# A change to a kernel

A Trainium2 kernel in raw Bass. Each change is traced through the code before it is run; then its result is given, and at the end why.

## The inputs

From the reference program:

~~~python
kernel_name = 'mk_gnn_resnorm_d4_gnn_r8_f93c7e'
~~~

The reference program's inputs, by name, type and shape:

~~~text
x: float32 [6250, 128]
src: int32 [106250]
dst: int32 [106250]
edge_type_40: int32 [106250]
L0_gnn_rFeatures: float32 [40, 128]
L0_gnn_relation_weights: float32 [40, 128, 128]
L0_gnn_loop_weight: float32 [128, 128]
L1_gnn_W: float32 [128, 256]
L1_gnn_att_src: float32 [4, 64]
L1_gnn_att_dst: float32 [4, 64]
L1_gnn_bias: float32 [256]
L1_gnn_fc_w: float32 [256, 128]
L1_gnn_fc_b: float32 [128]
L2_gnn_W_proj: float32 [128, 128]
L2_gnn_score_src: float32 [1, 4, 32]
L2_gnn_score_tgt: float32 [1, 4, 32]
L2_gnn_W_skip: float32 [128, 128]
L2_gnn_bias: float32 [128]
~~~

## The kernel

This version passes the check below. Parts that the changes do not touch are left out, as marked.

~~~python
import concourse.bass as bass
from concourse import mybir
from contextlib import ExitStack
fp32 = mybir.dt.float32
bf16 = mybir.dt.bfloat16
i32 = mybir.dt.int32
u8 = mybir.dt.uint8
ALU = mybir.AluOpType
ACT = mybir.ActivationFunctionType
AX = mybir.AxisListType
DVE_ENGINE = [mybir.EngineType.DVE]
PE_ENGINE = [mybir.EngineType.PE]
P = 128
D = 128
# ... lines 15 to 23 left out
NTP = NT + 1
NP = NTP * P
LAST = N - (NT - 1) * P
EJ = -(-E // P)
ELAST = E - (P - 1) * EJ
SU = 16
EJP = -(-EJ // SU) * SU
NCH = -(-(EJ + NT) // 16) * 16
CQ = 4
NQ = NCH // CQ
RING = 4
SLOTS = P * NCH
# ... lines 36 to 39 left out
def sweep(eng, stages, tiles=None, count=NQ, straight=False):
# ... lines 41 to 55 left out
    if straight:
# ... lines 57 to 63 left out
def gnn_resnorm_kernel(nc, x_in, src_in, dst_in, type_in, rfeat, relw, loopw,
# ... lines 65 to 67 left out
    with ctx:
        def sb(name, shape, dt, where=ctx):
            return where.enter_context(nc.sbuf_tensor(name, shape, dt))
        def sem(name, where=None):
            if where is None:
                return ctx.enter_context(nc.semaphore(name))
            where.sems.append(nc.alloc_semaphore(name))
            return where.sems[-1]
        class Phase(ExitStack):
            def __init__(self):
                super().__init__()
                self.sems = []
            def __exit__(self, *exc):
                if self.sems and exc[0] is None:
                    nc.clear_and_free_semaphores(self.sems)
                    nc.all_engine_barrier()
                return super().__exit__(*exc)
        s_tick = sem("waits_taken")
        ps = ctx.enter_context(nc.psum_tensor("ps", [P, 8, 512], fp32))
# ... lines 87 to 89 left out
        k1_tab = nc.dram_tensor("k1_tab", [P, NCH, HEADS * F1 + HEADS], fp32, kind="Internal").ap()
        x3_tab = nc.dram_tensor("x3_tab", [NP, D], fp32, kind="Internal").ap()
        zo_tab = nc.dram_tensor("zo_tab", [P, NCH, ZW], fp32, kind="Internal").ap()
        hb_tab = nc.dram_tensor("hb_tab", [P, NCH, 2 * P], u8, kind="Internal").ap()
        rec_tab = nc.dram_tensor("rec_tab", [SLOTS + P * EJP, 4], i32, kind="Internal").ap()
        dl_tab = nc.dram_tensor("dl_tab", [NCH, P], bf16, kind="Internal").ap()
        x_sb = sb("x_sb", [P, NTP, D], fp32)
        ident = sb("ident", [P, P], fp32)
        ident_b = sb("ident_b", [P, P], bf16)
        lane = sb("lane", [P, P], fp32)
        part = sb("part", [P, 1], fp32)
        src_row = sb("src_row", [P, NCH], i32)
        chunk_tile = sb("chunk_tile", [1, NCH], i32)
        pair_tile = sb("pair_tile", [1, NPAIR], i32)
        pair_at = sb("pair_at", [1, NPAIR], i32)
        pair_ok = sb("pair_ok", [P, NPAIR, 2], fp32)
        early = ctx.enter_context(ExitStack())
        y_row = sb("y_row", [P, NCH], i32, early)
        dl_f = sb("dl_f", [P, NCH], fp32, early)
        with Phase() as ph:
# ... lines 110 to 118 left out
            row_i = sb("row_i", [P, EJP], i32, ph)
            pay = sb("pay", [P, EJP, 4], i32, ph)
# ... lines 121 to 126 left out
            src_e = sb("src_e", [P, EJP], i32, ph)
            dst_e = sb("dst_e", [P, EJP], i32, ph)
            typ_e = sb("typ_e", [P, EJP], i32, ph)
# ... lines 130 to 133 left out
            tmp_i = sb("tmp_i", [P, EJP], i32, ph)
# ... lines 135 to 141 left out
            nch_i = sb("nch_i", [P, NT], i32, ph)
            ends = sb("ends", [P, NT], fp32, ph)
            end_col = sb("end_col", [NT, 1], fp32, ph)
            chunk_no = sb("chunk_no", [NT, NCH], fp32, ph)
            past = sb("past", [NT, NCH], fp32, ph)
            npr_f = sb("npr_f", [P, NT], fp32, ph)
            npr_i = sb("npr_i", [P, NT], i32, ph)
# ... lines 149 to 186 left out
            s_y = sem("y_products", ph)
# ... lines 188 to 199 left out
            with nc.Block() as block:
                @block.sync
                def _(sp):
# ... lines 203 to 213 left out
                    for c in range(2):
                        sp.dma_start(rec_tab[0:SLOTS, :].rearrange("(p c) w -> p c w", p=P)
                                     [:, c * (NCH // 2):(c + 1) * (NCH // 2), :],
                                     pay[:, 0:NCH // 2, :]).then_inc(s_blank, 16)
# ... lines 218 to 235 left out
                def _(pool):
                    nc.gpsimd.iota(lane[:], pattern=[[1, P]], base=0, channel_multiplier=0,
# ... lines 238 to 242 left out
                    nc.gpsimd.iota(chunk_no[:], pattern=[[1, NCH]], base=0, channel_multiplier=0,
                                   allow_small_or_imprecise_dtypes=True).then_inc(s_iota, 1)
                    pool.wait_ge(s_blank, 32)
                    for j in range(EJ):
# ... lines 247 to 250 left out
                        nc.gpsimd.indirect_dma_start(
                            out=rec_tab, out_offset=bass.IndirectOffsetOnAxis(ap=row_i[:, j:j + 1], axis=0),
# ... lines 253 to 255 left out
                def _(dve):
# ... lines 257 to 266 left out
                    v.memset(pay[:, 0:NCH // 2, 1:2], NT * P).then_inc(s_blank_made, 1)
                    v.memset(pay[:, 0:NCH // 2, 2:3], -1).then_inc(s_blank_made, 1)
# ... lines 269 to 280 left out
                    link(v.tensor_scalar(tri[:], lane[:], part[:, 0:1], None, ALU.is_gt))
                    v.nop().then_inc(s_id, 1)
                    link(v.tensor_scalar(ident[:], lane[:], part[:, 0:1], None, ALU.is_equal))
                    v.nop().then_inc(s_id, 1)
                    link(v.tensor_copy(ident_b[:], ident[:]))
# ... lines 286 to 314 left out
                    def rows(a, b):
# ... lines 316 to 321 left out
                        link(v.scalar_tensor_tensor(out=rank[:, w], in0=tmp_f[:, w], scalar=float(NCH),
                                                    in1=rank[:, w], op0=ALU.mult, op1=ALU.add))
                        link(v.tensor_scalar(tmp_f[:, w], tile_b[:, w], float(NT), None, ALU.is_ge))
                        link(v.scalar_tensor_tensor(out=tmp_f[:, w], in0=own_row[:, w], scalar=float(SLOTS),
# ... lines 326 to 347 left out
                    rows(0, CUT)
# ... lines 349 to 358 left out
                    rows(CUT, EJP)
# ... lines 360 to 363 left out
                    for c in range(2):
                        h = slice(c * NCH // 2, (c + 1) * NCH // 2)
                        dve.wait_ge(s_tile, c + 1)
                        link(v.tensor_copy(chunk_tile[0:1, h], ps[0:1, 4 + c, 0:NCH // 2]))
# ... lines 368 to 386 left out
                    link(v.tensor_scalar(pair_at[:], pair_tmp[:], float(NCH - 2), None, ALU.min))
# ... lines 388 to 391 left out
                    for m in range(GROUPS):
                        dve.wait_ge(s_y, m + 1)
# ... lines 394 to 400 left out
                def _(act):
                    for t in range(NA):
                        act.wait_ge(s_hot, t + 1)
                        if t:
                            act.wait_ge(s_cnt_a, t)
                        nc.scalar.activation(junk[:], eq[:, t, :], ACT.Copy, accum_out=cnt[:, t:t + 1])\
                          .then_inc(s_cnt_a, 1)
                    for m in range(XG):
                        a, b = 4 * m, min(4 * m + 4, NTP)
                        act.wait_ge(s_xtp, m + 1)
                        nc.scalar.activation(x_t[:, a * P:b * P], ps[:, 6 + m % 2, 0:(b - a) * P], ACT.Copy)\
                          .then_inc(s_xt, 1)
                @block.tensor
                def _(pe):
# ... lines 415 to 422 left out
                    for m in range(XG):
# ... lines 424 to 426 left out
                        for t in range(a, b):
                            last = nc.tensor.transpose(ps[:, 6 + m % 2, (t - a) * P:(t - a + 1) * P],
                                                       x_sb[:, t, :], ident[:])
# ... lines 430 to 435 left out
                    for c in range(2):
                        nc.tensor.matmul(ps[0:1, 4 + c, 0:NCH // 2], onesf[0:NT, 0:1],
                                         past[:, c * NCH // 2:(c + 1) * NCH // 2], start=True, stop=True)\
# ... lines 439 to 444 left out
                    nc.tensor.matmul(ps[0:1, 7, 0:NPAIR], onesf[0:NT, 0:1], pair_past[:, 0:NPAIR],
                                     start=True, stop=True)
                    nc.tensor.matmul(ps[:, 0, 0:NPAIR + 1], odd_rows[:], pair_past[:], start=True, stop=True)\
                      .then_inc(s_pt, 1)
                    pe.wait_ge(s_free, 1)
                    pe.wait_ge(s_w, 48)
                    for m in range(GROUPS):
                        if m >= 2:
                            pe.wait_ge(s_yc, m - 1)
                        for k in range(UN):
                            t, g = divmod(UN * m + k, GRP)
# ... lines 456 to 498 stand in the diff
                    pool.wait_ge(s_free, q - (RING - 1))
                for c in range(CQ):
                    nc.gpsimd.indirect_dma_start(
                        out=ring[:, s, c, 0:width], out_offset=None, in_=table,
                        in_offset=bass.IndirectOffsetOnAxis(ap=rows[:, q * CQ + c:q * CQ + c + 1], axis=0))\
                      .then_inc(s_gath[s], 16)
            return gather
        def gathered(q, s):
            if isinstance(q, int):
                return (q // RING + 1) * 16 * CQ
# ... lines 509 to 540 left out
        lane_ps = ps[:, 7, 0:P]
# ... lines 542 to 545 left out
        def hot_quad(q, out_ap, op=ALU.is_equal):
            return nc.vector.tensor_tensor(
                out_ap, lane_ps.unsqueeze(1).broadcast_to([P, CQ, P]),
                dl_f[:, bass.ds(q * CQ, CQ)].unsqueeze(2).broadcast_to([P, CQ, P]), op)
# ... lines 550 to 584 left out
        acc = sb("acc", [P, NTP, HEADS * F1 + HEADS], fp32, acc0)
        with Phase() as ph:
            W = D + 1
            ring = sb("ring_0", [P, RING, CQ, W], fp32, ph)
            hots = sb("hots_0", [P, RING, CQ, P], fp32, ph)
            dl_b = sb("dl_b_0", [P, RING, CQ * P], bf16, ph)
            bytes_0 = sb("hot_bytes_0", [P, RING, CQ, 2 * P], u8, ph)
            s_byt = sem("hot_bytes_made_0", ph)
            s_bst = [sem(f"hot_bytes_stored_0_{s}", ph) for s in range(RING)]
            s_ini = sem("acc_cleared_0", ph)
            s_gath = [sem(f"gathered_0_{s}", ph) for s in range(RING)]
            s_hot = sem("hot_0", ph)
# ... lines 597 to 607 stand in the diff
                        sp.dma_start(dl_b[:, s, :], dl_tab.rearrange("(q c) e -> q (c e)", c=CQ)[bass.ds(q, 1), :]
                                     .broadcast_to([P, CQ * P])).then_inc(s_dl[s], 16)
                    def keep_bytes(q, s):
                        sp.wait_ge(s_byt, q * 2 + 2)
                        sp.dma_start(zo_tab[:, bass.ds(q * CQ, CQ), D:ZW], bytes_0[:, s].bitcast(fp32))\
                          .then_inc(s_bst[s], 16)
                        sp.dma_start(hb_tab[:, bass.ds(q * CQ, CQ), :], bytes_0[:, s]).then_inc(s_bst[s], 16)
                    sweep(sp, [(2, targets), (0, keep_bytes)], straight=True)
                    for s in range(RING):
# ... lines 617 to 630 stand in the diff
                            dve.wait_ge(s_sum, q - (RING - 1))
                        hot_quad(q, hots[:, s]).then_inc(s_hot, 1)
                    def hot_bytes(q, s):
                        dve.wait_ge(s_dl[s], loaded(q, s))
                        if not isinstance(q, int) or q >= RING:
                            dve.wait_ge(s_bst[s], 2 * (loaded(q, s) - 16))
                        nc.vector.tensor_scalar(bytes_0[:, s, :, 0:P],
                                                dl_b[:, s, :].rearrange("p (c e) -> p c e", e=P),
                                                part[:, 0:1], None, ALU.is_equal).then_inc(s_byt, 1)
                        hot_quad(q, bytes_0[:, s, :, P:2 * P]).then_inc(s_byt, 1)
                    tiles = TilesAhead(DVE_ENGINE)
                    def add(q, s):
                        dve.wait_ge(s_sum, q + 1)
                        if not isinstance(q, int) or q >= 1:
                            dve.wait_ge(s_acc, q * CQ)
                        for c in range(CQ):
                            a = acc[:, bass.ds(tiles[q, c], 1), 0:W].rearrange("p t w -> p (t w)")
                            ins = nc.vector.tensor_tensor(a, sum_of(s, c), a, ALU.add)
                            ins.then_inc(s_acc, 1)
                            if c < CQ - 1:
                                dve.wait_ge(s_acc, q * CQ + (c + 1))
                    sweep(dve, [(1, hot), (0, add), (0, hot_bytes),
# ... lines 653 to 658 stand in the diff
                        if not isinstance(q, int) or q >= 2:
                            pe.wait_ge(s_acc, (q - 1) * CQ)
                        for c in range(CQ):
                            last = nc.tensor.matmul(sum_of(s, c), hots[:, s, c, :], ring[:, s, c, :],
                                                    start=True, stop=True)
                        last.then_inc(s_sum, 1)
                    sweep(pe, [(0, total)], straight=True)
        def split_bf16(link, exact, parts, rest):
            v = nc.vector
            link(v.tensor_copy(parts(0), exact))
            link(v.tensor_tensor(rest, exact, parts(0), ALU.subtract))
# ... lines 670 to 676 left out
        def dense_layer(name, ph, first, k, f, fc_in, fc_b, h_b, w_in, s_in, d_in, skip_in, skip_b,
# ... lines 678 to 681 left out
            RS = 3
            turn_a, made_a, turn_b = ((0, 1), (2, 3), (4, 5)) if first else ((0, 1, 2, 3), (4, 5), (6, 7))
            made_b = (6, 7, 0, 1, 2, 3) if first else (0, 1, 2, 3, 4, 5)
            feats = acc[:, :, 0:k * D]
# ... lines 686 to 691 left out
            rows = sb(f"rows_{name}", [P, RS, 4, hf + 2 * HEADS], fp32, ph)
# ... lines 693 to 715 left out
            s_c = sem(f"products_added_{name}", ph)
# ... lines 717 to 730 left out
            with nc.Block() as block:
                @block.sync
                def _(sp):
# ... lines 734 to 745 left out
                    for g, (a, b) in enumerate(FOURS):
                        sp.wait_ge(s_rows, b)
                        sp.dma_start(tab[:, a:b, 0:hf + HEADS], rows[:, g % RS, 0:b - a, 0:hf + HEADS])\
# ... lines 749 to 757 left out
                def _(dve):
                    v = nc.vector
                    link = linker(dve, s_l)
                    if first:
                        v.tensor_scalar(den[:, :, 0], acc[:, :, D], 1.0, None, ALU.max).then_inc(s_deg, 1)
                        dve.wait_ge(s_fc, 16)
                        v.tensor_tensor(fc[:, 0, :], fc[:, 0, :], ident[:], ALU.add).then_inc(s_wr, 1)
                        dve.wait_ge(s_rt, 1)
                        link(v.reciprocal(den[:], den[:]))
                    else:
                        link(v.reciprocal(den[:], acc[:, :, k * D:k * D + HEADS]))
                    for a, b in PIECES:
                        if first:
                            v.tensor_tensor(feats[:, a:b, :], acc[:, a:b, 0:D],
                                            den[:, a:b, :].broadcast_to([P, b - a, D]), ALU.mult).then_inc(s_h, 1)
                        else:
                            v.tensor_tensor(feats[:, a:b, :].rearrange("p t (h f) -> p t h f", h=HEADS),
                                            acc[:, a:b, 0:k * D].rearrange("p t (h f) -> p t h f", h=HEADS),
# ... lines 776 to 784 left out
                    def add(g):
# ... lines 786 to 788 left out
                        if first:
                            v.scalar_tensor_tensor(out=x_sb[:, a:b, :], in0=made, scalar=0.0, in1=x_sb[:, a:b, :],
                                                   op0=ALU.max, op1=ALU.add).then_inc(s_c, 1)
                        else:
                            v.tensor_tensor(x_sb[:, a:b, :], made, x_sb[:, a:b, :], ALU.add).then_inc(s_c, 1)
                    def centre(p):
                        a, b = PIECES[p]
                        dve.wait_ge(s_c, NG if p == 2 else 4 * p + 4)
# ... lines 797 to 814 left out
                    def read(g):
# ... lines 816 to 820 left out
                        for t in range(a, b):
# ... lines 822 to 825 left out
                            if t == NT and not first:
                                v.memset(rows[:, r, t - a, hf:hf + HEADS], -BIG)
                                v.tensor_copy(rows[:, r, t - a, hf + HEADS:], made[:, hf + HEADS:hf + 2 * HEADS])
                                v.tensor_copy(rows[:, r, t - a, 0:hf], made[:, 0:hf]).then_inc(s_rows, 1)
                            else:
                                v.tensor_copy(rows[:, r, t - a, :], made[:, 0:hf + 2 * HEADS]).then_inc(s_rows, 1)
# ... lines 832 to 856 left out
                def _(pool):
                    for g, (a, b) in enumerate(FOURS):
                        pool.wait_ge(s_rows, b)
                        if first:
                            nc.gpsimd.tensor_copy(a_src[:, a:b, :], rows[:, g % RS, 0:b - a, hf:hf + HEADS])
                        nc.gpsimd.tensor_copy(a_dst[:, a:b, :], rows[:, g % RS, 0:b - a, hf + HEADS:])\
                          .then_inc(s_as, 1)
# ... lines 864 to 915 left out
                def _(pe):
                    def turn(g):
# ... lines 918 to 921 left out
                        for n in range(k):
                            for t in range(a, b):
                                last = nc.tensor.transpose(ps[:, turn_a[g % 2 * k + n], (t - a) * P:(t - a + 1) * P],
                                                           feats[:, t, n * P:(n + 1) * P], ident[:])
                        last.then_inc(s_ta, 1)
                    def product(g):
                        a, b = FOURS[g]
                        pe.wait_ge(s_sa, k * (g + 1))
                        if g >= 2:
                            pe.wait_ge(s_c, g - 1)
# ... lines 932 to 937 left out
                    def x_turn(g):
# ... lines 939 to 942 left out
                        for t in range(a, b):
                            last = nc.tensor.transpose(ps[:, turn_b[g % 2], (t - a) * P:(t - a + 1) * P],
                                                       x_sb[:, t, :], ident[:])
# ... lines 946 to 965 left out
                    pe.wait_ge(s_c, NG)
# ... lines 967 to 970 left out
        def source_maximum(name, f, t_tab, keep_tab, most):
            W = HEADS * f + HEADS
            RW = W + SPLIT_W
            HP = 3 * HEADS
            with Phase() as ph:
                ring = sb(f"ring_{name}", [P, RING, CQ, RW], fp32, ph)
# ... lines 977 to 986 left out
                s_ini = sem(f"constants_{name}", ph)
# ... lines 988 to 999 left out
                with nc.Block() as block:
                    @block.sync
                    def _(sp):
                        def keep(q, s):
                            sp.wait_ge(s_gath[s], gathered(q, s))
                            sp.dma_start(keep_tab[:, bass.ds(q * CQ, CQ), :],
                                         ring[:, s, :, 0:W]).then_inc(s_keep[s], 16)
                        sweep(sp, [(0, keep)], straight=True)
                        for s in range(RING):
                            sp.wait_ge(s_keep[s], NQ // RING * 16)
                    @block.gpsimd
                    def _(pool):
                        nc.gpsimd.iota(place_no[:], pattern=[[HP, CQ], [1, HEADS]], base=0, channel_multiplier=0,
                                       allow_small_or_imprecise_dtypes=True).then_inc(s_no, 1)
                        def gather(q, s):
                            if q >= RING:
                                pool.wait_ge(s_pack, q - (RING - 1))
                                pool.wait_ge(s_keep[s], loaded(q, s) - 16)
                                pool.sem_inc(s_tick, 1)
                            for c in range(CQ):
                                nc.gpsimd.indirect_dma_start(
                                    out=ring[:, s, c, :], out_offset=None, in_=t_tab,
                                    in_offset=bass.IndirectOffsetOnAxis(
                                        ap=src_row[:, q * CQ + c:q * CQ + c + 1], axis=0))\
                                  .then_inc(s_gath[s], 16)
                        sweep(pool, [(0, gather)], straight=True)
                    @block.vector
                    def _(dve):
# ... lines 1028 to 1030 left out
                        link(v.tensor_copy(lane_ps, lane[:]))
# ... lines 1032 to 1037 left out
                        v.tensor_copy(pick[:], pick_1[:].unsqueeze(2).broadcast_to([CQ * HP, CQ * HEADS, P]))\
                         .then_inc(s_ini, 1)
                        v.tensor_scalar(far[:], ident[:].unsqueeze(1).broadcast_to([P, HEADS, P]), -BIG, None,
                                        ALU.mult).then_inc(s_ini, 1)
# ... lines 1042 to 1060 left out
                        sweep(dve, [(0, reduce(0)), (0, reduce(1)), (0, top(0)), (0, reduce(2)), (0, top(1)),
                                    (0, reduce(3)), (0, top(2)), (2, other), (0, tiles.ahead),
                                    (0, top(3))], straight=True)
                    @block.scalar
                    def _(act):
                        def pack(q, s):
                            act.wait_ge(s_gath[s], gathered(q, s))
                            if not isinstance(q, int) or q >= RING:
                                act.wait_ge(s_turn, q - (RING - 1))
                            nc.scalar.activation(parts[:, s, :].rearrange("p (c w) -> p c w", w=HP),
                                                 ring[:, s].bitcast(bf16)[:, :, 2 * W:2 * RW], ACT.Copy)\
                              .then_inc(s_pack, 1)
                        def line(q, s):
                            act.wait_ge(s_turn, q + 1)
                            if not isinstance(q, int) or q >= RING:
                                act.wait_ge(s_spread, (q - RING) * CQ + CQ)
                            nc.scalar.activation(lines[:, s, :], turned(s), ACT.Copy).then_inc(s_line, 1)
                        sweep(act, [(2, pack), (1, line)], straight=True)
                    @block.tensor
                    def _(pe):
                        pe.wait_ge(s_ini, 2)
# ... lines 1082 to 1100 left out
                        sweep(pe, [(1, turn), (0, spread)], straight=True)
        def target_rows(name, ph, a_src, a_dst, most, exp_n, own):
# ... lines 1103 to 1107 left out
            with nc.Block() as block:
                @block.vector
                def _(dve):
                    v = nc.vector
                    link = linker(dve, s_l)
                    link(v.tensor_copy(both[:, :, 0:HEADS], a_dst[:]))
                    link(v.tensor_tensor(most[:], most[:], a_src[:], ALU.max))
                    link(v.tensor_tensor(own[:], a_src[:], a_dst[:], ALU.add))
                    link(v.scalar_tensor_tensor(out=own[:], in0=own[:], scalar=0.2, in1=own[:],
                                                op0=ALU.mult, op1=ALU.max))
                    link(v.tensor_tensor(most[:], most[:], a_dst[:], ALU.add))
                    m = both[:, :, HEADS:2 * HEADS]
                    link(v.scalar_tensor_tensor(out=m, in0=most[:], scalar=0.2, in1=most[:],
                                                op0=ALU.mult, op1=ALU.max))
                    v.tensor_tensor(own[:], own[:], m, ALU.subtract).then_inc(s_m, 1)
                    split_bf16(link, both[:], lambda k: exp_n[:, :, k, :], rest[:])
                @block.scalar
                def _(act):
                    act.wait_ge(s_m, 1)
                    nc.scalar.activation(own[:], own[:], ACT.Exp).then_inc(s_g, 1)
        def attend_pairs(name, f, t_tab, keep_tab, exp_n, own):
            hf = HEADS * f
            W = hf + HEADS
            HW = 3 * 2 * HEADS
            OP = 4
            NO = NPAIR // OP
            OC = 2 * OP
            ZR, HR, WR, MS = 4, 8, 2, 3
            HB_AHEAD = 2
            with Phase() as ph:
                ring = sb(f"ring_{name}", [P, ZR, OP, 2, W], fp32, ph)
                hb = sb(f"hot_bytes_{name}", [P, HR, OP, 2, 2 * P], u8, ph)
                msg = sb(f"msg_{name}", [P, MS, OC, W], fp32, ph)
# ... lines 1141 to 1144 left out
                s_ini = sem(f"acc_begun_{name}", ph)
# ... lines 1146 to 1162 left out
                def rows_of(g):
                    return ring[:, g % ZR].rearrange("p a c w -> p (a c) w")
# ... lines 1165 to 1173 left out
                with nc.Block() as block:
                    @block.sync
                    def _(sp):
# ... lines 1177 to 1182 left out
                        def rows_in(g):
                            if g >= ZR:
                                sp.wait_ge(s_msg, g - ZR + 1)
                            for a in range(OP):
                                sp.dma_start(ring[:, g % ZR, a], keep_tab[:, bass.ds(places[g // 4][g % 4 * OP + a], 2), :])\
                                  .then_inc(s_row[g % ZR], 16)
                        places = {}
                        for g in range(-HB_AHEAD, NO):
                            if g + HB_AHEAD < NO:
                                if (g + HB_AHEAD) % 4 == 0:
                                    b = (g + HB_AHEAD) // 4
                                    places.pop(b - 2, None)
                                    places[b] = registers([mybir.EngineType.SP], pair_at, b * 4, NCH - 2)
                                bytes_in(g + HB_AHEAD)
                            if g == 2:
                                sp.dma_start(acc[:, :, 0:W], t_tab[:, 0:W].rearrange("(t p) w -> p t w", p=P))\
# ... lines 1199 to 1202 left out
                    def _(pool):
                        for g in range(NO):
                            pool.wait_ge(s_e, g + 1)
                            if g >= MS:
                                pool.wait_ge(s_sum, (g - MS + 1) * OP)
                            nc.gpsimd.tensor_tensor(
                                msg[:, g % MS, :, 0:hf].rearrange("p c (h f) -> p c h f", f=f),
                                rows_of(g)[:, :, 0:hf].rearrange("p c (h f) -> p c h f", f=f),
                                msg[:, g % MS, :, hf:W].unsqueeze(3).broadcast_to([P, OC, HEADS, f]), ALU.mult)\
                              .then_inc(s_msg, 1)
                    @block.vector
                    def _(dve):
                        v = nc.vector
                        v.tensor_scalar(most_ok[:], pair_ok[:].rearrange("p a c -> p (a c)"), -1.0, BIG,
                                        ALU.add, ALU.mult).then_inc(s_ini, 1)
                        dve.wait_ge(s_ini, 1)
# ... lines 1219 to 1225 left out
                        def score_sum(g):
                            dve.wait_ge(s_row[g % ZR], loaded_pairs(g, ZR))
                            dve.wait_ge(s_s, 6 * g + 1)
                            v.tensor_tensor(score_of(g), sent_part(g, 0), rows_of(g)[:, :, hf:W], ALU.add)\
# ... lines 1230 to 1244 left out
                        def begin():
                            dve.wait_ge(s_own, 16)
                            a = acc[:, :, 0:hf].rearrange("p t (h f) -> p t h f", f=f)
                            v.tensor_tensor(a, a, own[:].unsqueeze(3).broadcast_to([P, NTP, HEADS, f]), ALU.mult)\
                             .then_inc(s_ini, 1)
                            v.tensor_copy(acc[:, :, hf:W], own[:]).then_inc(s_ini, 1)
                            dve.wait_ge(s_ini, 3)
                        def add(g, a):
# ... lines 1253 to 1255 left out
                            t = acc[:, bass.ds(tiles[g % 4 * OP + a], 1), 0:W].rearrange("p t w -> p (t w)")
                            v.tensor_tensor(t, ps[:, a, 0:W], t, ALU.add).then_inc(s_acc, 1)
# ... lines 1258 to 1285 left out
                    def _(act):
# ... lines 1287 to 1291 left out
                        def exponential(g):
# ... lines 1293 to 1295 left out
                            nc.scalar.activation(msg[:, g % MS, :, hf:W], score_of(g), ACT.Exp).then_inc(s_e, 1)
# ... lines 1297 to 1308 left out
                    def _(pe):
# ... lines 1310 to 1319 left out
                        def total(g):
                            pe.wait_ge(s_msg, g + 1)
                            pe.wait_ge(s_hot, g + 1)
                            for a in range(OP):
                                if g >= 1:
                                    pe.wait_ge(s_acc, (g - 1) * OP + a + 1)
                                for c in range(2):
                                    last = nc.tensor.matmul(ps[:, a, 0:W], hots[:, g % WR, 2 * a + c, :],
# ... lines 1328 to 1338 left out
        def attend_batches(name, f, t_tab, a_dst, last_neg, top_neg):
            hf = HEADS * f
            W = hf + HEADS
            HW = 3 * HEADS
            BC = 16
            NB = NCH // BC
            ZR, HR, WR, NR = 3, 3, 2, 4
            GROUPS = ((0, 3), (3, 6), (6, 9), (9, 12), (12, 14), (14, 16))
            NG = len(GROUPS)
            with Phase() as ph:
                ring = sb(f"ring_{name}", [P, ZR, BC, W], fp32, ph)
                msg = sb(f"msg_{name}", [P, WR, BC, W], fp32, ph)
# ... lines 1351 to 1363 left out
                s_ini = sem(f"targets_split_{name}", ph)
# ... lines 1365 to 1382 left out
                def sums(c):
                    bank, at = (c // 3, c % 3) if c < 12 else (4 + (c - 12) // 2, c % 2)
                    return ps[:, bank, at * W:(at + 1) * W]
# ... lines 1386 to 1397 left out
                with nc.Block() as block:
                    @block.sync
                    def _(sp):
                        for b in range(NB):
                            if b >= HR:
                                sp.wait_ge(s_hot, b - HR + 1)
                            sp.dma_start(hb[:, b % HR], hb_tab[:, b * BC:(b + 1) * BC, :]).then_inc(s_hb[b % HR], 16)
                    @block.gpsimd
                    def _(pool):
                        for b in range(NB):
                            if b >= ZR:
                                pool.wait_ge(s_m, 2 * (b - ZR + 1))
                            for c in range(BC):
                                nc.gpsimd.indirect_dma_start(
                                    out=ring[:, b % ZR, c, :], out_offset=None, in_=t_tab,
                                    in_offset=bass.IndirectOffsetOnAxis(
                                        ap=src_row[:, b * BC + c:b * BC + c + 1], axis=0))\
                                  .then_inc(s_gath[b % ZR], 16)
                    @block.vector
                    def _(dve):
                        v = nc.vector
                        link = linker(dve, s_l)
                        link(v.memset(acc[:, :, 0:D + HEADS], 0.0))
# ... lines 1421 to 1425 left out
                        v.nop().then_inc(s_ini, 1)
                        def scores(b):
# ... lines 1428 to 1433 left out
                            v.tensor_tensor(sent, sent, ring[:, b % ZR, :, hf:W], ALU.add).then_inc(s_sc, 1)
# ... lines 1435 to 1450 left out
                        def messages(b):
                            dve.wait_ge(s_f, b + 1)
                            for c0 in range(0, BC, BC // 2):
                                c = slice(c0, c0 + BC // 2)
                                v.tensor_tensor(
                                    msg[:, b % WR, c, 0:hf].rearrange("p c (h f) -> p c h f", f=f),
                                    ring[:, b % ZR, c, 0:hf].rearrange("p c (h f) -> p c h f", f=f),
# ... lines 1458 to 1461 left out
                        def add(b, n):
                            dve.wait_ge(s_sum, NG * b + n + 1)
                            s = b % NR
                            for c in range(*GROUPS[n]):
                                at = b * BC + c
                                tile = tiles[at // CQ, at % CQ]
                                a = acc[:, bass.ds(tile, 1), 0:W].rearrange("p t w -> p (t w)")
# ... lines 1469 to 1492 left out
                        dve.wait_ge(s_acc, NCH)
                        dve.wait_ge(s_last, NCH)
# ... lines 1495 to 1497 left out
                    def _(act):
# ... lines 1499 to 1503 left out
                        def shift(b):
# ... lines 1505 to 1514 left out
                            nc.scalar.activation(msg[:, b % WR, :, hf:W], low[:, b % WR], ACT.Exp,
# ... lines 1516 to 1528 left out
                    def _(pe):
                        tiles = TilesAhead(PE_ENGINE)
                        pe.wait_ge(s_ini, 1)
# ... lines 1532 to 1543 left out
                        def lanes(b):
                            pe.wait_ge(s_lt, b + 1)
                            nc.tensor.transpose(lane_row(b), lane_top[:, b % NR, :], ident[:]).then_inc(s_row, 1)
# ... lines 1547 to 1550 left out
                        def totals(b):
                            pe.wait_ge(s_hot, b + 1)
                            for n, (c0, c1) in enumerate(GROUPS):
# ... lines 1554 to 1574 left out
        with Phase() as l1:
# ... lines 1576 to 1580 left out
            with Phase() as ph:
# ... lines 1582 to 1584 left out
            with Phase() as ph:
                target_rows("n1", ph, a_src, a_dst, most, exp_n, own)
            attend_pairs("e1", F1, t1_tab, k1_tab, exp_n, own)
        def normalize_block(name):
            with Phase() as ph:
                ln_dve, ln_act = normalizer(name, ph)
                s_l = sem(f"arithmetic_{name}", ph)
                with nc.Block() as block:
                    @block.vector
                    def _(dve):
                        ln_dve(dve, linker(dve, s_l))
                    @block.scalar
                    def _(act):
                        ln_act(act)
        with Phase() as l2:
# ... lines 1600 to 1603 left out
            with Phase() as ph:
# ... lines 1605 to 1607 left out
            with Phase() as ph:
# ... lines 1609 to 1614 left out
                with nc.Block() as block:
                    @block.vector
                    def _(dve):
# ... lines 1618 to 1621 left out
                        link(v.tensor_tensor(den[:], acc[:, :, D:D + HEADS], rf, ALU.mult))
# ... lines 1623 to 1625 left out
                        a = acc[:, :, 0:D]
# ... lines 1627 to 1637 left out
                    def _(act):
                        nc.scalar.activation(last_neg[:], last_neg[:], ACT.Exp, bias=top_neg[:, 0:1], scale=-1.0)\
                          .then_inc(s_rf, 1)
                        act.wait_ge(s_low, 1)
                        nc.scalar.activation(low[:], low[:], ACT.Exp).then_inc(s_ex, 1)
# ... lines 1643 to 1645 left out
        with Phase() as l3:
# ... lines 1647 to 1662 left out
            with Phase() as ph:
                s_l = sem("arithmetic_u0", ph)
                s_f = sem("square_sums_u0", ph)
                s_t = sem("squares_and_roots_u0", ph)
                s_u = sem("unit_ready", ph)
                s_o = sem("unit_stored", ph)
                with nc.Block() as block:
                    @block.vector
                    def _(dve):
                        v = nc.vector
                        link = linker(dve, s_l)
                        capsule_norm(dve, link, x_sb, unit, s_f, s_t, 0)
                        v.nop().then_inc(s_u, 1)
                    @block.scalar
                    def _(act):
                        nc.scalar.activation(u[:], x_sb[:], ACT.Square).then_inc(s_t, 1)
                        act.wait_ge(s_f, 1)
                        nc.scalar.activation(nrm[:], nrm[:], ACT.Sqrt).then_inc(s_t, 1)
                    @block.sync
                    def _(sp):
                        sp.wait_ge(s_u, 1)
                        sp.dma_start(x3_tab.rearrange("(t p) d -> p t d", p=P), unit[:]).then_inc(s_o, 16)
                        sp.wait_ge(s_o, 16)
            def first_round(name):
                OC = 8
                NO = NCH // OC
                ZR, WR = 5, 2
                with Phase() as ph:
# ... lines 1691 to 1717 left out
                    s_t = sem(f"squares_and_roots_{name}", ph)
# ... lines 1719 to 1723 left out
                    with nc.Block() as block:
                        @block.sync
                        def _(sp):
                            def bytes_in(g):
                                if g >= ZR:
                                    sp.wait_ge(s_hot, g - ZR + 1)
                                sp.dma_start(hb[:, g % ZR], hb_tab[:, g * OC:(g + 1) * OC, :]).then_inc(s_hb[g % ZR], 16)
                            def keep(g):
                                sp.wait_ge(s_z[g % ZR], rows_gathered(g))
                                sp.dma_start(zo_tab[:, g * OC:(g + 1) * OC, 0:D], z[:, g % ZR]).then_inc(s_zst[g % ZR], 16)
                            for g in range(-3, NO):
                                if g + 3 < NO:
                                    bytes_in(g + 3)
                                if g >= 0:
                                    keep(g)
                            for s in range(ZR):
                                sp.wait_ge(s_zst[s], NO // ZR * 16)
                        @block.gpsimd
                        def _(pool):
                            for g in range(NO):
                                if g >= ZR:
                                    pool.wait_ge(s_msg, g - ZR + 1)
                                    pool.wait_ge(s_zst[g % ZR], use(g) - 16)
                                    pool.sem_inc(s_tick, 1)
                                for c in range(OC):
                                    nc.gpsimd.indirect_dma_start(
                                        out=z[:, g % ZR, c, :], out_offset=None, in_=x3_tab,
                                        in_offset=bass.IndirectOffsetOnAxis(
                                            ap=src_row[:, g * OC + c:g * OC + c + 1], axis=0))\
                                      .then_inc(s_z[g % ZR], 16)
                        @block.vector
                        def _(dve):
# ... lines 1756 to 1803 left out
                            for k in range(-1, NO + 1):
# ... lines 1805 to 1830 left out
                                if late and k % 2 == 0 and k // 2 * 16 < NCH:
                                    tiles.load(k // 2)
                            dve.wait_ge(s_acc, NCH)
                            v.nop().then_inc(s_f, 1)
                            capsule_norm(dve, linker(dve, s_l), u_sum, u, s_f, s_t, 0)
                            v.nop().then_inc(s_go, 1)
                        @block.scalar
                        def _(act):
# ... lines 1839 to 1862 left out
                            nc.scalar.activation(u[:], u_sum[:], ACT.Square).then_inc(s_t, 1)
                            act.wait_ge(s_f, 2)
                            nc.scalar.activation(nrm[:], nrm[:], ACT.Sqrt).then_inc(s_t, 1)
                        @block.tensor
                        def _(pe):
# ... lines 1868 to 1889 left out
                            for k in range(-2, NO):
                                if k + 2 < NO:
                                    expand(k + 2)
                                    if k % 2 and (k + 3) * OC < NCH:
# ... lines 1894 to 1896 left out
            def later_rounds(name, rounds):
                OP = 4
                NO = NPAIR // OP
                OC = 2 * OP
                ZR, WR = 6, 2
                parts = [(0, 13), (13, 26), (26, 38), (38, NTP)]
                with Phase() as ph:
# ... lines 1904 to 1955 left out
                    with nc.Block() as block:
                        @block.sync
                        def _(sp):
                            for g in range(rounds * NO):
                                o = g % NO
                                if o % 4 == 0:
                                    places = registers([mybir.EngineType.SP], pair_at, o, NCH - 2)
                                if g >= ZR:
                                    sp.wait_ge(s_msg, g - ZR + 1)
                                    sp.wait_ge(s_hot, g - ZR + 1)
                                for a in range(OP):
                                    sp.dma_start(zo[:, g % ZR, a],
                                                 zo_tab[:, bass.ds(places[o % 4 * OP + a], 2), :])\
                                      .then_inc(s_z[g % ZR], 16)
# ... lines 1970 to 1991 left out
                        def _(dve):
# ... lines 1993 to 2038 left out
                            for r in range(rounds):
# ... lines 2040 to 2068 left out
                                for n, (a, b) in enumerate(parts):
                                    dve.wait_ge(s_sq, 4 * r + n + 1)
                                    v.tensor_reduce(norms(a, b), capsules(u, a, b), AX.X, ALU.add).then_inc(s_ss, 1)
                                for n, (a, b) in enumerate([(parts[0][0], parts[1][1]), (parts[2][0], parts[3][1])]):
# ... lines 2073 to 2080 left out
                        def _(act):
# ... lines 2082 to 2102 left out
                            for r in range(rounds):
# ... lines 2104 to 2117 left out
                                for n, (a, b) in enumerate([(parts[0][0], parts[1][1]), (parts[2][0], parts[3][1])]):
# ... lines 2119 to 2155 left out
            with Phase() as ph:
# ... lines 2157 to 2159 left out
                s_o = sem("result_stored", ph)
                with nc.Block() as block:
                    @block.vector
                    def _(dve):
                        link = linker(dve, s_l)
                        link(nc.vector.tensor_tensor(x_sb[:], x_sb[:], u[:], ALU.add))
                        ln_dve(dve, link)
                        nc.vector.nop().then_inc(s_x, 1)
                    @block.scalar
                    def _(act):
                        ln_act(act)
                    @block.sync
                    def _(sp):
                        sp.wait_ge(s_x, 1)
                        sp.dma_start(out[0:(NT - 1) * P, :].rearrange("(t p) d -> p t d", p=P),
                                     x_sb[:, 0:NT - 1, :]).then_inc(s_o, 16)
                        sp.dma_start(out[(NT - 1) * P:N, :], x_sb[0:LAST, NT - 1, :]).then_inc(s_o, 16)
                        sp.wait_ge(s_o, 32)
# ... lines 2178 to 2195 left out
~~~

## The check

Each version is built for the chip and then run in the instruction-level simulator with its race detector on. The run must end, and the outputs must be finite and agree with the reference within bounds. A version can fail by a data race, a semaphore race, a deadlock, NaN or inf, wrong values, a read of memory that it has not written, or a refusal by the build. The simulator fills memory that was never written with NaN and refuses most reads of bytes that still belong to an earlier tile.

## Change 1, to the kernel above

~~~diff
--- before.py
+++ after.py
@@ -456,43 +456,6 @@
                             last = nc.tensor.matmul(ps[:, m % 2 * UN + k, :], x_t[:, t * P:(t + 1) * P],
                                                     w0[:, 4 * g:4 * g + 4, :], start=True, stop=True)
                         last.then_inc(s_y, 1)
-        with Phase() as ph:
-            rec = sb("rec", [P, NCH, 4], i32, ph)
-            dl_t = sb("dl_t", [P, -(-NCH // P), P], bf16, ph)
-            s_r = sem("records_in", ph)
-            s_c = sem("records_unpacked", ph)
-            s_t = sem("dl_transposed", ph)
-            s_d = sem("dl_rows_ready", ph)
-            s_o = sem("dl_rows_stored", ph)
-            BL = -(-NCH // P)
-            with nc.Block() as block:
-                @block.sync
-                def _(sp):
-                    sp.dma_start(rec[:], rec_tab[0:SLOTS, :].rearrange("(p c) w -> p c w", p=P)).then_inc(s_r, 16)
-                    sp.wait_ge(s_d, BL)
-                    for b in range(BL):
-                        rows = min(P, NCH - b * P)
-                        sp.dma_start(dl_tab[b * P:b * P + rows, :], dl_t[0:rows, b, :]).then_inc(s_o, 16)
-                    sp.wait_ge(s_o, 16 * BL)
-                @block.vector
-                def _(dve):
-                    v = nc.vector
-                    dve.wait_ge(s_r, 16)
-                    v.tensor_copy(dl_f[:], rec[:, :, 2]).then_inc(s_c, 1)
-                    v.tensor_copy(y_row[:], rec[:, :, 0]).then_inc(s_c, 1)
-                    v.tensor_copy(src_row[:], rec[:, :, 1]).then_inc(s_c, 1)
-                    for b in range(BL):
-                        rows = min(P, NCH - b * P)
-                        dve.wait_ge(s_t, b + 1)
-                        v.tensor_copy(dl_t[0:rows, b, :], ps[0:rows, b, 0:P]).then_inc(s_d, 1)
-                    dve.wait_ge(s_c, 3)
-                @block.tensor
-                def _(pe):
-                    pe.wait_ge(s_c, 1)
-                    for b in range(BL):
-                        rows = min(P, NCH - b * P)
-                        nc.tensor.transpose(ps[0:rows, b, 0:P], dl_f[:, b * P:b * P + rows], ident[:])\
-                          .then_inc(s_t, 1)
         def gather_quads(pool, table, rows, ring, s_gath, s_free, width):
             def gather(q, s):
                 if q >= RING:
@@ -597,11 +560,31 @@
             s_sum = sem("summed_0", ph)
             s_acc = sem("added_0", ph)
             s_dl = [sem(f"targets_0_{s}", ph) for s in range(RING)]
+            rec = sb("rec", [P, NCH, 4], i32, ph)
+            dl_t = sb("dl_t", [P, -(-NCH // P), P], bf16, ph)
+            s_r = [sem(f"records_in_{n}", ph) for n in range(2)]
+            s_y = sem("gather_rows_known", ph)
+            s_c = sem("targets_and_sources_unpacked", ph)
+            s_t = sem("dl_transposed", ph)
+            s_d = sem("dl_rows_ready", ph)
+            s_o = sem("dl_rows_stored", ph)
+            BL = -(-NCH // P)
+            rec_cut = [(0, P), (P, NCH)]
+            def turned_dl(b):
+                return ps[0:min(P, NCH - b * P), 4 + b // 4, b % 4 * P:(b % 4 + 1) * P]
             def sum_of(s, c):
                 return ps[:, 2 * (s % 2) + c // 3, c % 3 * W:(c % 3 + 1) * W]
             with nc.Block() as block:
                 @block.sync
                 def _(sp):
+                    for n, (a, b) in enumerate(rec_cut):
+                        sp.dma_start(rec[:, a:b, :], rec_tab[0:SLOTS, :].rearrange("(p c) w -> p c w", p=P)[:, a:b, :])\
+                          .then_inc(s_r[n], 16)
+                    for b in range(BL):
+                        rows = min(P, NCH - b * P)
+                        sp.wait_ge(s_d, b + 1)
+                        sp.dma_start(dl_tab[b * P:b * P + rows, :], dl_t[0:rows, b, :]).then_inc(s_o, 16)
+                    sp.wait_ge(s_o, 16 * BL)
                     def targets(q, s):
                         if not isinstance(q, int) or q >= RING:
                             sp.wait_ge(s_byt, (q - RING) * 2 + 1)
@@ -617,14 +600,32 @@
                         sp.wait_ge(s_bst[s], NQ // RING * 32)
                 @block.gpsimd
                 def _(pool):
-                    pool.wait_ge(s_ini, 2)
+                    pool.wait_ge(s_y, 1)
                     gather = gather_quads(pool, y_tab, y_row, ring, s_gath, s_sum, D)
-                    sweep(pool, [(0, gather)], straight=True)
+                    def gather_known(q, s):
+                        if q == rec_cut[1][0] // CQ:
+                            pool.wait_ge(s_y, 2)
+                        gather(q, s)
+                    sweep(pool, [(0, gather_known)], straight=True)
                 @block.vector
                 def _(dve):
-                    nc.vector.memset(acc[:], 0.0).then_inc(s_ini, 1)
-                    nc.vector.memset(ring[:], 1.0).then_inc(s_ini, 1)
-                    nc.vector.tensor_copy(lane_ps, lane[:]).then_inc(s_ini, 1)
+                    v = nc.vector
+                    def unpack_rows(n):
+                        a, b = rec_cut[n]
+                        dve.wait_ge(s_r[n], 16)
+                        v.tensor_copy(y_row[:, a:b], rec[:, a:b, 0]).then_inc(s_y, 1)
+                    v.memset(ring[:, :, :, D:W], 1.0).then_inc(s_ini, 1)
+                    v.tensor_copy(lane_ps, lane[:]).then_inc(s_ini, 1)
+                    unpack_rows(0)
+                    v.memset(acc[:], 0.0).then_inc(s_ini, 1)
+                    unpack_rows(1)
+                    v.tensor_copy(dl_f[:], rec[:, :, 2]).then_inc(s_c, 1)
+                    v.tensor_copy(src_row[:], rec[:, :, 1]).then_inc(s_c, 1)
+                    for b in range(BL):
+                        rows = min(P, NCH - b * P)
+                        dve.wait_ge(s_t, b + 1)
+                        v.tensor_copy(dl_t[0:rows, b, :], turned_dl(b)).then_inc(s_d, 1)
+                    dve.wait_ge(s_c, 2)
                     dve.wait_ge(s_ini, 3)
                     def hot(q, s):
                         if not isinstance(q, int) or q >= RING:
@@ -653,6 +654,10 @@
                                 (0, tiles.ahead)], straight=True)
                 @block.tensor
                 def _(pe):
+                    pe.wait_ge(s_c, 1)
+                    for b in range(BL):
+                        nc.tensor.transpose(turned_dl(b), dl_f[:, b * P:min((b + 1) * P, NCH)], ident[:]).then_inc(s_t, 1)
+                    pe.wait_ge(s_ini, 2)
                     def total(q, s):
                         pe.wait_ge(s_hot, q + 1)
                         pe.wait_ge(s_gath[s], gathered(q, s))
~~~

### Trace

1. The diff, hunk by hunk.
- Hunk 1 removes the unpack phase: `rec`, `dl_t`, `s_r`, `s_c`, `s_t`, `s_d`, `s_o`, transposes into `ps` banks 0.., and that phase's closing clear and barrier.
- Hunk 2 declares these in the aggregation phase, adds `s_y`, `rec_cut`, and `turned_dl(b)` in bank `4 + b // 4`.
- Hunk 2 also puts two `rec` loads and the `dl_tab` stores ahead of SP's sweep.
- Hunk 3: Pool waits on `s_y` in place of `s_ini`; DVE sets only `ring[:, :, :, D:W]`, reorders the three `s_ini` increments and unpacks `rec`.
- Hunk 4: PE runs the transposes, then waits on `s_ini >= 2`.

2. Sizes. N and E are left out. `parts` ending in `(38, NTP)` suggests NTP near 50. `first_round` waits `NO // ZR * 16` with OC = 8 and ZR = 5, so NCH is a multiple of 40, and of 16, hence of 80. `ps[0:1, 4 + c, 0:NCH // 2]` gives NCH ≤ 1024, so BL ≤ 8.

3. Banks. `turned_dl(b)` uses bank 4 for b = 0..3 and bank 5 for b = 4..7, never bank 7 (`lane_ps`). `sum_of` uses banks 0 to 3. So no bank is shared with the sweep. In the removed code each b had a bank of its own; now four blocks share one.

4. Who touches bank 4, and when? PE: after `pe.wait_ge(s_c, 1)` it issues BL transposes with no wait between them. DVE: `dve.wait_ge(s_t, b + 1)` and then `v.tensor_copy(dl_t[0:rows, b, :], turned_dl(b))`.
- b = 0: DVE waits for `s_t >= 1` and reads bank 4, columns 0:128, partitions 0:128.
- PE's transpose 1 writes bank 4, columns 128:256, from partition 0. It waits neither on `s_d` nor on anything from DVE after `s_c >= 1`.
- DVE's read 0 waits only on transpose 0, so transposes 1, 2 and 3 are unordered against it. The same holds for read 1 against transposes 2 and 3.
- If BL > 5, read 4 is unordered against transpose 5 in bank 5.

Is BL at least 2? `rec_cut = [(0, P), (P, NCH)]` needs NCH > 128 for a non-empty second load, and with multiples of 80 that means NCH ≥ 160. With about 50 tiles plus EJ it is probably several hundred. The pair (read 0, transpose 1) therefore exists.

5. Do disjoint columns save it? The Trainium skill, page "PSUM — Partial Sum Buffer", states that two different engines on one bank and quadrant collide even at disjoint columns, and that guarding goes by bank and quadrant, not by address. Both accesses cover quadrant 0.

Does another wait order them? DVE copies `src_row` after `dl_f`, so the transposes may have finished in time before read 0 starts, but only the wait on `s_t >= 1` links the two streams. `dve.wait_ge(s_c, 2)` comes after the loop and counts DVE's own work. No printed line orders the read after the later writes: this is a PSUM bank conflict.

6. A neighbouring case: `v.tensor_copy(lane_ps, lane[:])` writes bank 7, and PE touches bank 7 nowhere in this block. DVE's reads of `lane_ps` in `hot_quad` follow `dve.wait_ge(s_ini, 3)`, which closes that one.

7. Pool lost `pool.wait_ge(s_ini, 2)`. Do the gathers meet the memset? They write `ring[:, s, c, 0:width]` with width D = 128, and the memset writes column 128 only, bytes 512:516 of each 516-byte row. The bytes are disjoint. PE reads `ring[:, s, c, :]` after `s_gath[s]` reaches `gathered(q, s)` (64 for q = 0) and after `s_ini >= 2`. Columns 0:128 come from the gathers and column 128 from the memset, so no unwritten byte is read.

8. `s_ini` is incremented by the `ring` memset (1), the `lane_ps` copy (2) and the `acc` memset (3), all on DVE. The PSUM page cited in step 5 calls VectorE's queue strict FIFO and says engine-attached increments fire on completion. With one engine incrementing, the value 2 is read as memset and copy done. The passing code's wait for 2 of 3 had this form too, though the page does not state completion order outright. `acc` is first read in `add`, after the wait for 3.

9. `y_row` and `s_y`. `unpack_rows(0)` waits `s_r[0] >= 16` and writes columns 0:128; `unpack_rows(1)` waits `s_r[1] >= 16` and writes 128:NCH. Each load has its own semaphore, so no partial count from the other load fills a wait.
- Pool, q = 0: offsets from columns 0..3, after `s_y >= 1`.
- q = 31: columns 124..127, still in the first part.
- q = 32 = 128 // 4: waits `s_y >= 2`, columns 128..131.
- Last q: columns NCH−4..NCH−1, behind the same wait.

The body of `sweep` is left out. `gather` already uses `if q >= RING`, so q is an int on Pool and the equality test fires.

10. `rec[:, :, 2]` and `rec[:, :, 1]` are read after both `s_r` waits on the DVE stream. PE reads `dl_f` after `s_c >= 1`, the first increment being the `dl_f` copy. `hot_quad` reads `dl_f` after `dve.wait_ge(s_c, 2)`. `src_row` is first read in later phases, behind this phase's barrier.

11. `dl_tab`. Store b waits `s_d >= b + 1`; `sp.wait_ge(s_o, 16 * BL)` is the full count of all stores and precedes `targets`. The reads of `dl_tab` thus see landed data. `rec_tab` was scattered in the first phase, whose exit barrier remains; the wait for the scatters' completion is in lines left out and unchanged.

12. Deadlock? The chain is SP loads → `s_r` → DVE → `s_c` → PE → `s_t` → DVE → `s_d` → SP → `s_o`. DVE gives all of `s_ini`, `s_y` and `s_c` before waiting on `s_t`. PE gives `s_t` before waiting on `s_ini`. No cycle forms.

13. Space. `rec` takes 16·NCH bytes a partition (at most 16 KiB) and `dl_t` 256·BL bytes (at most 2 KiB), beside `ring` 8256, `hots` 8192, `dl_b` 4096 and `bytes_0` 4096. The total cannot be formed because the sizes of `acc` and others are left out. Seven more semaphores are small against the 256 on the core, of which some are reserved. The operands are legal: fp32 transposes into PSUM, and a bf16 copy out to SBUF.

14. Weighing. Apart from what rests on lines left out, the SBUF, DRAM and semaphore orderings close on printed waits. The one open fault is step 4: DVE's read of `turned_dl(0)` in bank 4 is unordered with PE's transposes 1 to 3 into the same bank and quadrants. The lack of ordering holds on every schedule, while an overlap in time is only possible. The Trainium skill does not say whether the race detector judges PSUM by bank or by byte. If by byte the version passes, since the columns are disjoint. The check names a PSUM bank conflict among data races, so the forecast is a failure there, early in this phase.

Verdict before the run: it fails with a data race (chance of passing: 30 in 100).

### Result

The version failed with a data race.

~~~text
PsumBankConflict: PSUM bank conflict (core 0): DVE READ(ps) and the earlier PE WRITE(ps) both use PSUM bank 4, partitions 0-31, and nothing orders them: the earlier instruction is PE instruction #563 and engine DVE is only synchronized with PE instructions through #560.
Prior Instruction I-19177 :  PE Matmult out=[dt.float32@ps_set+2432:[[4096, 128], [1, 128]]] in=[dt.float32@ident_set:[[128, 128], [1, 128]], dt.float32@dl_f_set+384:[[880, 128], [1, 128]]] start_tensor_calc=True stop_tensor_calc=True is_transpose=True tile_size=(128, 128) tile_position=(0, 0)  update:S[dl_transposed]++1
Current Instruction I-8770 : DVE TensorCopy wait:S[dl_transposed]>=1 out=[dt.bfloat16@dl_t_set:[[896, 128], [1, 128]]] in=[dt.float32@ps_set+2048:[[4096, 128], [1, 128]]]  update:S[dl_rows_ready]++1
~~~

## Trying a fix

Step 4 found this: the DVE read at `ps` offset 2048 is block 0, PE #563 at 2432 is transpose 3, both in bank 4, and `s_t >= 1` covers only #560. Every read must wait for all BL transposes; separate banks would enter `sum_of`'s banks.

~~~diff
--- before.py
+++ after.py
@@ -624,5 +624,5 @@
                     for b in range(BL):
                         rows = min(P, NCH - b * P)
-                        dve.wait_ge(s_t, b + 1)
+                        dve.wait_ge(s_t, BL)
                         v.tensor_copy(dl_t[0:rows, b, :], turned_dl(b)).then_inc(s_d, 1)
                     dve.wait_ge(s_c, 2)
~~~

With 880 columns BL is 7, and PE issues all seven transposes after `s_c >= 1` alone, so the larger wait is reachable and closes no cycle. Banks 4 and 5 get no later PE write in this phase. No space or semaphore is added. The remaining risk is a fault that the early stop hid, for instance Pool's gathers beside the strided `ring` memset; the printed bytes are disjoint, so a pass is likely. Chance of passing: 86 in 100.

The patched version passed the check.

The run confirms the larger wait in the simulator; the patched version was not run on a chip. The patch cures the fault but adds more order than needed. "Every read must wait for all BL transposes" is false: reads 0 to 3 need only transposes 0 to 3, the writers of bank 4. It gives up the overlap of those reads with transposes 4 to 6 in bank 5. In the run that passed, the detector reported no other such conflict.

## Why change 1 failed

The rule that decides the case is in the Trainium skill, "PSUM — Partial Sum Buffer": two engines on one bank and quadrant collide even at disjoint columns. The removed code had the same `b + 1` wait, but `ps[0:rows, b, 0:P]` gave each block its own bank.

On a chip an overlap in time would raise a collision error and can give wrong reads, per that page; not run.

The trace in hindsight. One sentence of step 14 is false: the check as printed lists a data race but does not name a PSUM bank conflict; only the result shows that such a conflict is reported as one. Step 4 decided the case, and step 5 rightly ruled out disjoint columns as a guard. The message names transpose 3, where step 4 singled out transpose 1; both are unordered.

The result settles step 14's doubt: the detector reports a conflict by bank and quadrant, at disjoint columns too. It also settles the sizes inferred in steps 2 and 4: NCH = 880 and BL = 7. So the bank 5 case exists too (read 4 against transposes 5 and 6, read 5 against 6), and the patched version's wait for 7 removes it. Steps 9, 11 and 13 rested on left-out lines. Step 8 assumed DVE completion order, which the simulator pass does not settle for the chip.

To carry over. When a change packs several TensorE outputs into one PSUM bank, recount each reader's wait per bank: every write by another engine to that bank and quadrant, not only that of the block being read, must be covered by the reader's wait, must itself wait for the read, or must be separated from the read by a phase's exit barrier.
